# A change to a kernel

A Trainium2 kernel in raw Bass. Each change is traced through the code before it is run; then its result is given, and at the end why.

## The inputs

From the reference program:

~~~python
kernel_name = 'mk_seq_postln_d2_jaxref_r4_4921a9'
~~~

The reference program's inputs, by name, type and shape:

~~~text
L0_attn_x: float32 [8, 512, 256]
L0_attn_conv_w: float32 [3, 256, 4]
L0_attn_conv_b: float32 [3, 256]
L0_attn_wr_w: float32 [3, 256, 256]
L0_attn_wr_b: float32 [3, 256]
L0_attn_wi_w: float32 [3, 256, 256]
L0_attn_wi_b: float32 [3, 256]
L0_attn_log_a: float32 [3, 256]
L0_attn_wo_w: float32 [3, 256, 256]
L0_attn_norm_w: float32 [3, 256]
L0_attn_norm_out_w: float32 [256]
L0_ffn_Wg: float32 [256, 8]
L0_ffn_W1: float32 [8, 256, 512]
L0_ffn_W2: float32 [8, 512, 256]
L1_attn_Wq: float32 [256, 256]
L1_attn_Wk: float32 [256, 256]
L1_attn_Wv: float32 [256, 256]
L1_attn_rel_table: float32 [511, 16]
L1_attn_gamma: float32 [256]
L1_attn_beta: float32 [256]
L1_ffn_router_w: float32 [256, 16]
L1_ffn_router_b: float32 [16]
L1_ffn_w1: float32 [16, 256, 512]
L1_ffn_b1: float32 [16, 512]
L1_ffn_w2: float32 [16, 512, 256]
L1_ffn_b2: float32 [16, 256]
~~~

## The kernel

This version passes the check below. Parts that the changes do not touch are left out, as marked.

~~~python
from contextlib import ExitStack
import numpy as np
import concourse.bass as bass
from concourse import mybir
F32 = mybir.dt.float32
F32R = mybir.dt.float32r
I32 = mybir.dt.int32
ALU = mybir.AluOpType
ACT = mybir.ActivationFunctionType
AX = mybir.AxisListType
P = 128
B, S, D = 8, 512, 256
T = B * S
TILES = T // P
DC = D // P
BANK = 512
LAYERS, TAPS = 3, 4
# ... lines 18 to 21 left out
COL_CONV, COL_CONV_B, COL_R_B, COL_I_B, COL_LOG_A, COL_NORM = 0, TAPS, TAPS + 1, TAPS + 2, TAPS + 3, TAPS + 4
COLS = TAPS + 5
class Stage:
    before = None
    def __init__(self, nc, ctx, tag):
        self.nc, self.ctx, self.tag, self.sems = nc, ctx, tag, []
        self.old, Stage.before = Stage.before, self
# ... lines 29 to 37 left out
    def sb(self, name, shape, dt=F32):
        return self.ctx.enter_context(self.nc.sbuf_tensor(f"{self.tag}_{name}", shape, dt))
    def ps(self, name, shape=(P, BANK), dt=F32):
        return self.ctx.enter_context(self.nc.psum_tensor(f"{self.tag}_{name}", list(shape), dt))
    def sem(self, name):
        sem = self.held.enter_context(self.nc.semaphore(f"{self.tag}_{name}"))
        self.sems.append(sem)
        return sem
# ... lines 46 to 49 left out
        self.eng, self.sem, self.n = eng, sem, 0
    def after(self, ins):
        self.n += 1
        ins.then_inc(self.sem, 1)
        self.eng.wait_ge(self.sem, self.n)
PAIRS = 4
# ... lines 56 to 59 left out
def recurrent_layers(nc, xT, gate_w, cols, h_out):
    with ExitStack() as ctx:
        st = Stage(nc, ctx, "rec")
        H = st.sb("H", [P, DC, B, PAD + S])
        W = st.sb("W", [P, LAYERS, 3, DC, D])
        CV = st.sb("CV", [P, LAYERS, DC, COLS])
        LNA = st.sb("LNA", [P, LAYERS, DC, 4])
# ... lines 67 to 71 left out
        R = st.sb("R", shape)
        I = st.sb("I", shape)
# ... lines 74 to 84 left out
        s_x = [st.sem(f"x_loaded{g}") for g in range(PAIRS)]
        s_w = [st.sem(f"weights_loaded{l}") for l in range(LAYERS)]
# ... lines 87 to 107 left out
        s_dve = st.sem("dve_chain")
# ... lines 109 to 114 left out
        def _(sp):
            for g in range(PAIRS):
                for c in range(DC):
                    sp.dma_start(H[:, c, GB * g:GB * (g + 1), PAD:], xv[:, c, GB * g:GB * (g + 1)]).then_inc(s_x[g], 16)
                if g == 0:
                    sp.dma_start(CV[:].rearrange("p l c k -> p (l c k)"), cols).then_inc(s_cv, 16)
                if g < LAYERS:
                    for m in range(3):
                        sp.dma_start(W[:, g, m], gate_w[g, m].rearrange("(c p) o -> p c o", p=P)).then_inc(s_w[g], 16)
# ... lines 124 to 137 left out
        def _(act):
            own = Chain(act, s_act)
            def conv_start(u):
                l, g = where(u)
                if l == 0:
                    act.wait_ge(s_x[g], 16 * DC)
# ... lines 144 to 148 left out
                for c in range(DC):
                    nc.scalar.activation(XC[u % XCS][:, c], H[:, c, GB * g:GB * (g + 1), PAD:], ACT.Identity,
                                         scale=CV[:, l, c, TAPS - 1:TAPS],
                                         bias=CV[:, l, c, COL_CONV_B:COL_CONV_B + 1]).then_inc(s_conv0, 1)
            def gate(u, m, dst, col):
                l, g = where(u)
                n = 2 * DC * GB * u + DC * GB * m
                for o in range(DC):
                    for b in range(GB):
                        n += 1
                        act.wait_ge(s_gate_mm, n)
                        nc.scalar.activation(dst[:, o, b], gate_ps[(n - 1) % 2][:], ACT.Sigmoid,
                                             bias=CV[:, l, o, col:col + 1]).then_inc(s_gate, 1)
# ... lines 162 to 170 left out
            def squares_of_decay(u):
# ... lines 172 to 175 left out
                for c in range(DC):
                    nc.scalar.activation(A2[u % 2][:, c], R[:, c], ACT.Exp,
                                         scale=LNA[:, l, c, 2:3]).then_inc(s_a2, 1)
# ... lines 179 to 181 left out
            def root(u):
                act.wait_ge(s_v, u + 1)
                own.after(nc.scalar.activation(A2[u % 2][:], A2[u % 2][:], ACT.Ln, scale=-1.0))
                nc.scalar.activation(A2[u % 2][:], A2[u % 2][:], ACT.Exp, scale=0.5).then_inc(s_root, 1)
# ... lines 186 to 193 left out
            def rms(u):
                for b in range(GB):
# ... lines 196 to 200 left out
                    nc.scalar.activation(RS[n % 2][:], RS[n % 2][:], ACT.Exp, scale=-0.5).then_inc(s_rs, 1)
# ... lines 202 to 233 left out
        def _(pe):
            pe.wait_ge(s_const, 5)
            def gate_products(u, first, last):
                l, g = where(u)
                if first == 0:
                    if g == 0:
                        pe.wait_ge(s_w[l], 16 * 3)
# ... lines 241 to 281 left out
        def _(dve):
            own = Chain(dve, s_dve)
            def conv(u):
                l, g = where(u)
                dve.wait_ge(s_conv0, DC * (u + 1))
                for tap in range(TAPS - 1):
                    if tap:
                        dve.wait_ge(s_dve, own.n)
                    for c in range(DC):
# ... lines 291 to 293 left out
                        if tap < TAPS - 2:
                            own.n += 1
                            ins.then_inc(s_dve, 1)
                        else:
                            ins.then_inc(s_conv, 1)
            def decay(u):
                l, g = where(u)
                dve.wait_ge(s_gate, 2 * DC * GB * u + DC * GB)
                for c in range(DC):
                    ins = nc.vector.tensor_scalar(LA[:, c], R[:, c], LNA[:, l, c, 1:2], LOG_MIN_DECAY, ALU.mult, ALU.max)
                    own.n += 1
                    ins.then_inc(s_dve, 1)
                dve.wait_ge(s_dve, own.n)
# ... lines 307 to 311 left out
                nc.vector.tensor_tensor(RT[u % 2][:], M[:, :, :, 1:], M[:, :, :, 0:S], ALU.subtract).then_inc(s_d, 1)
                dve.wait_ge(s_gate, 2 * DC * GB * (u + 1))
                dve.wait_ge(s_conv, DC * (u + 1))
                nc.vector.tensor_tensor(IX[u % 2][:], I[:], XC[u % XCS][:], ALU.mult).then_inc(s_ix, 1)
            def decay_square(u):
                dve.wait_ge(s_a2, DC * (u + 1))
                nc.vector.tensor_scalar(A2[u % 2][:], A2[u % 2][:], 1.0, -1e-6, ALU.subtract, ALU.min).then_inc(s_v, 1)
            def state(u):
# ... lines 320 to 325 left out
                for c in range(DC):
                    for b in range(GB):
                        scan = nc.vector.tensor_tensor_scan(HS[u % 2][:, c, b], RT[u % 2][:, c, b], IX[u % 2][:, c, b],
                                                            0.0, ALU.mult, ALU.add)
                scan.then_inc(s_h, 1)
            def normalise(u):
                l, g = where(u)
                for b in range(GB):
                    n = GB * u + b
                    dve.wait_ge(s_rs, n + 1)
                    for o in range(DC):
                        nc.vector.scalar_tensor_tensor(out=H[:, o, GB * g + b, PAD:], in0=y_ps[b][o][:],
                                                       scalar=CV[:, l, o, COL_NORM:COL_NORM + 1], in1=RS[n % 2][:],
                                                       op0=ALU.mult, op1=ALU.mult).then_inc(s_norm, 1)
# ... lines 340 to 345 left out
            for step in range(UNITS + 1):
                if step < UNITS:
                    decay_square(step)
                if step + 2 < UNITS:
                    conv(step + 2)
                if step < UNITS:
                    state(step)
                if step >= 1:
                    normalise(step - 1)
                if step + 1 < UNITS:
# ... lines 356 to 364 stand in the diff
        X = [st.sb(f"X{k}", [P, QT, D]) for k in range(N)]
        Y = [st.sb(f"Y{k}", [P, QT, D]) for k in range(N)]
# ... lines 367 to 384 stand in the diff
            z_ps = [st.ps(f"z{k}") for k in range(DC)]
        if router is not None:
            E = router.shape[1]
            WG = st.sb("WG", [P, DC, E])
            L_ps = st.ps("L")
# ... lines 390 to 399 stand in the diff
        s_mv1 = st.sem("y_moments")
        s_rstd1 = st.sem("y_rstd")
        s_mv = st.sem("moments")
        s_rstd = st.sem("rstd_ready")
        s_z = st.sem("z_ready")
        s_zt = st.sem("z_transposed")
        s_zc = st.sem("z_transpose_copied")
        s_lg = st.sem("logits_product")
        s_st = [st.sem(f"z_stored{k}") for k in range(N)]
# ... lines 409 to 415 stand in the diff
        def channels(a, q):
            return a.rearrange("(c p) t -> p c t", p=P)[:, :, QT * P * q:QT * P * (q + 1)]
        @block.sync
        def _(sp):
            def load(q):
                if rms_w is not None:
                    if q >= 2:
# ... lines 423 to 445 stand in the diff
                load(q)
# ... lines 447 to 459 stand in the diff
        @block.gpsimd
# ... lines 461 to 478 stand in the diff
                pe.wait_ge(s_yt_in[q % 2], 16 * (q // 2 + 1))
                for pair in range(QT // 2):
                    n = QT // 2 * q + pair
                    if n >= QT:
                        pe.wait_ge(s_y, 2 * (n - QT + 1))
                    for t in range(2):
                        j = 2 * pair + t
                        for c in range(DC):
                            at = t * D + c * P
                            mm = nc.tensor.transpose(y_ps[n % QT][:, at:at + P], YT[q % 2][:, c, j * P:(j + 1) * P], ident[:])
                    mm.then_inc(s_yt, 1)
            def z_transposes(q):
                pe.wait_ge(s_z, QT * (q + 1))
                for c in range(DC):
                    if q >= 1:
                        pe.wait_ge(s_zc, DC * (q - 1) + c + 1)
                    for j in range(QT):
                        mm = nc.tensor.transpose(z_ps[c][:, j * P:(j + 1) * P], Y[q % N][:, j, c * P:(c + 1) * P], ident[:])
# ... lines 497 to 505 left out
            if router is not None:
                pe.wait_ge(s_w, 16 * weights)
            for step in range(GROUPS + T_LAG + 1):
                if rms_w is not None and step < GROUPS:
                    y_transposes(step)
                if transposed and 0 <= step - T_LAG < GROUPS:
                    z_transposes(step - T_LAG)
                if router is not None and step - T_LAG >= 1:
                    logit_products(step - T_LAG - 1)
        @block.scalar
        def _(act):
            own = Chain(act, s_act)
            act.preload_act_table_set("natural_log_exp_and_others")
            act.wait_ge(s_eps, 3)
            def inverse_root(dst, src, bias, scale, done):
                own.after(nc.scalar.activation(dst, src, ACT.Ln, bias=bias, scale=scale))
                nc.scalar.activation(dst, dst, ACT.Exp, scale=-0.5).then_inc(done, 1)
            def first(q):
                k = q % N
                if q >= N and (rms_w is not None or affine is not None):
                    act.wait_ge(s_sum, q - N + 1)
                if rms_w is not None:
                    for j in range(QT):
                        n = QT // 2 * q + j // 2
                        act.wait_ge(s_yt, n + 1)
                        own.after(nc.scalar.activation(junk[:], y_ps[n % QT][:, (j % 2) * D:(j % 2 + 1) * D], ACT.Square,
                                                       accum_out=rstd1[:, k, j]))
                    inverse_root(rstd1[:, k], rstd1[:, k], eps[:, 1:2], 1.0 / D, s_rstd1)
# ... lines 534 to 544 stand in the diff
                if router is not None and q >= 2:
                    act.wait_ge(s_lg, q - 1)
# ... lines 547 to 559 stand in the diff
            def moments(src, stat, out, q, done):
                for j in range(QT):
                    own.n += 1
                    nc.vector.bn_stats(stat[:, q % N, j], src[:, j]).then_inc(s_dve, 1)
                dve.wait_ge(s_dve, own.n)
                for j in range(QT):
                    own.n += 1
                    ins = nc.vector.bn_aggr(out[:, q % N, j], stat[:, q % N, j])
                    if j < QT - 1:
                        ins.then_inc(s_dve, 1)
                own.n -= 1
                dve.wait_ge(s_dve, own.n)
                ins.then_inc(done, 1)
            def y_moments(q):
                dve.wait_ge(s_x[q % N], loads * (q // N + 1))
# ... lines 575 to 585 stand in the diff
                    dve.wait_ge(s_rstd1, q + 1)
                    if q >= N:
                        dve.wait_ge(s_st[k], 16 * (q // N))
                        if transposed:
                            dve.wait_ge(s_zt, DC * (q - N + 1))
# ... lines 591 to 627 stand in the diff
def identity(nc, ident, s_zero):
    with nc.Block() as block:
        @block.gpsimd
        def _(pool):
            nc.gpsimd.memset(ident[:], 0.0).then_inc(s_zero, 1)
            pool.wait_ge(s_zero, 1)
            nc.gpsimd.affine_select(out=ident[:], in_=ident[:], compare_op=ALU.not_equal, fill=1.0, base=0,
                                    pattern=[[-1, P]], channel_multiplier=1)
# ... lines 636 to 640 left out
def constants(nc, C, s):
    with nc.Block() as block:
        @block.gpsimd
        def _(pool):
            nc.gpsimd.iota(C["iota"][:], [[1, C["iota"].shape[1]]], base=0, channel_multiplier=0,
                           allow_small_or_imprecise_dtypes=True)
            nc.gpsimd.iota(C["token"][:], [[P, TILES]], base=1, channel_multiplier=1, allow_small_or_imprecise_dtypes=True)
            nc.gpsimd.memset(C["ones"][:], 1.0).then_inc(s, 1)
            nc.gpsimd.memset(C["below"][:], 1.0).then_inc(s, 1)
            pool.wait_ge(s, 2)
            nc.gpsimd.affine_select(out=C["below"][:], in_=C["below"][:], compare_op=ALU.is_gt, fill=0.0, base=0,
                                    pattern=[[1, P]], channel_multiplier=-1)
BITS = 30
def route(nc, tag, E, K, C, logits, bias, comb_out, TOK, TE, background=(), zeroed=()):
    NT = slot_tiles(E, K)
    CAP = T // E
    with ExitStack() as ctx:
        st = Stage(nc, ctx, tag)
        big = [P, E, TILES]
# ... lines 660 to 668 left out
        LB = st.sb("LB", [P, TILES, E])
        CB = st.sb("CB", [P, TILES, E])
# ... lines 671 to 712 left out
        s_comb = st.sem("weights_ready")
# ... lines 714 to 717 left out
        s_st = st.sem("weights_stored")
        s_dve = st.sem("dve_chain")
        block = ctx.enter_context(nc.Block())
        TURNS = TILES * K // SLOTS_AT_ONCE
        flat = lambda t: t[:].rearrange("p e j -> p (e j)")
        over_j = lambda t: t.unsqueeze(2).to_broadcast(big)
        over_e = lambda t: t.unsqueeze(1).to_broadcast(big)
        @block.sync
        def _(sp):
            if bias is not None:
                sp.dma_start(BI[:], bias.partition_broadcast(P)).then_inc(s_b, 16)
            if zeroed:
                sp.wait_ge(s_zeros, 1)
# ... lines 731 to 739 stand in the diff
        def _(pool):
            if zeroed:
                nc.gpsimd.memset(zeros[:], 0.0).then_inc(s_zeros, 1)
            nc.gpsimd.memset(KEEP[:], 1.0).then_inc(s_set, 1)
            nc.gpsimd.iota(WE[:, :, 0], [[-1, E]], base=E, channel_multiplier=0, allow_small_or_imprecise_dtypes=True).then_inc(s_set, 1)
# ... lines 745 to 757 stand in the diff
            def count(rhs, n):
                step[0] += 1
                pe.wait_ge(s_mask, step[0])
                nc.tensor.matmul(cnt_ps[:, 0:n], C["ones"][:], rhs, start=True, stop=True).then_inc(s_count, 1)
            def ranks(mask):
                step[0] += 1
                pe.wait_ge(s_mask, step[0])
                nc.tensor.matmul(rank_ps[:, 0:E * TILES], C["below"][:], flat(mask), start=True, stop=True)
                nc.tensor.matmul(tot_ps[:, 0:E * TILES], C["ones"][:], flat(mask), start=True, stop=True).then_inc(s_count, 1)
            if K == 1:
                with pe.Fori(0, BITS // 2) as i:
                    pe.wait_ge(s_mask, i + 1)
                    nc.tensor.matmul(cnt_ps[:, 0:3 * E], C["ones"][:], cnt3[:].rearrange("p c e -> p (c e)"),
# ... lines 771 to 775 left out
            def fill(g, half, first=False, last=False):
                pe.wait_ge(s_oh, g + 1)
                for r in range(SLOTS_AT_ONCE):
                    pe.wait_ge(s_loh, g * SLOTS_AT_ONCE + (r + 1))
                    nc.tensor.matmul(tok_ps[:, 0:NT], LOH[half][:, r], HOH[half][:, r],
                                     start=first and r == 0, stop=last and r == SLOTS_AT_ONCE - 1).then_inc(s_free, 1)
            for g in range(2):
                fill(g, g, first=g == 0)
# ... lines 784 to 789 left out
        def _(dve):
            own = Chain(dve, s_dve)
            v = nc.vector
            step = [0]
            def after(ins):
                own.after(ins)
# ... lines 796 to 810 left out
            if bias is not None:
                dve.wait_ge(s_b, 16)
                after(v.tensor_tensor(LB[:], logits[:], BI[:].unsqueeze(1).to_broadcast([P, TILES, E]), ALU.add))
                src = LB
            else:
                src = logits
            after(v.tensor_reduce(m1[:], src[:], AX.X, ALU.max))
            v.tensor_tensor(LB[:], src[:], m1[:].unsqueeze(2).to_broadcast([P, TILES, E]), ALU.subtract).then_inc(s_sub, 1)
# ... lines 819 to 822 left out
            if K == 1:
# ... lines 824 to 826 left out
                with dve.Fori(0, BITS // 2) as i:
                    n0 = own.n
                    v.tensor_tensor(cand[:], thr[:].unsqueeze(1).to_broadcast([P, 3, E]), bits[:], ALU.bitwise_or).then_inc(s_dve, 1)
                    dve.wait_ge(s_dve, i * 7 + (n0 + 1))
                    v.tensor_tensor(A3[:], PR[:].unsqueeze(1).to_broadcast([P, 3, E, TILES]),
                                    cand[:].bitcast(F32).unsqueeze(3).to_broadcast([P, 3, E, TILES]), ALU.is_ge).then_inc(s_dve, 1)
                    dve.wait_ge(s_dve, i * 7 + (n0 + 2))
                    v.tensor_reduce(cnt3[:], A3[:], AX.X, ALU.add).then_inc(s_mask, 1)
                    dve.wait_ge(s_count, i + 1)
                    v.tensor_scalar(need3[:].rearrange("p c e -> p (c e)"), cnt_ps[:, 0:3 * E], float(CAP), None, ALU.is_ge).then_inc(s_dve, 1)
                    dve.wait_ge(s_dve, i * 7 + (n0 + 3))
                    v.tensor_reduce(need[:], need3[:].rearrange("p c e -> p e c"), AX.X, ALU.add).then_inc(s_dve, 1)
                    dve.wait_ge(s_dve, i * 7 + (n0 + 4))
                    v.tensor_tensor(pick[:], need[:], bits[:, 0], ALU.mult).then_inc(s_dve, 1)
                    dve.wait_ge(s_dve, i * 7 + (n0 + 5))
                    v.tensor_tensor(thr[:], thr[:], pick[:], ALU.bitwise_or).then_inc(s_dve, 1)
                    v.tensor_scalar(bits[:], bits[:], 2, None, ALU.logical_shift_right).then_inc(s_dve, 1)
                    dve.wait_ge(s_dve, i * 7 + (n0 + 7))
# ... lines 845 to 861 left out
                v.tensor_tensor(CB[:].rearrange("p j e -> p e j"), OH[0][:], PR[:], ALU.mult).then_inc(s_comb, 1)
            else:
# ... lines 864 to 874 left out
                v.tensor_tensor(CB[:], CB[:], m2[:].unsqueeze(2).to_broadcast([P, TILES, E]), ALU.mult).then_inc(s_comb, 1)
# ... lines 876 to 895 left out
            def one_hots(g, half):
# ... lines 897 to 902 left out
                for r in range(SLOTS_AT_ONCE):
                    k, j = (0, bass.ds(g * SLOTS_AT_ONCE + r, 1)) if K == 1 else (r, bass.ds(g, 1))
                    v.tensor_scalar(LOH[half][:, r], C["iota"][:, 0:P], LO[:, k, j], C["token"][:, j],
                                    ALU.is_equal, ALU.mult).then_inc(s_loh, 1)
# ... lines 907 to 920 left out
def experts(nc, tag, E, K, xe, TOK, TE, W1, W2, w_loaded, ident, outs, biases=None):
    NT = slot_tiles(E, K)
    R = 2 * SLOTS_AT_ONCE
    with ExitStack() as ctx:
        st = Stage(nc, ctx, tag)
# ... lines 926 to 929 left out
        Y = [st.sb(f"Y{r}", [P, D]) for r in range(R)]
# ... lines 931 to 949 left out
        s_y = st.sem("rows_ready")
# ... lines 951 to 953 left out
        def _(sp):
            if biases is not None:
                sp.dma_start(B1[:], biases[0].rearrange("e f -> (e f)").partition_broadcast(P)).then_inc(s_bias, 16)
                sp.dma_start(B2[:], biases[1].rearrange("e f -> (e f)").partition_broadcast(P)).then_inc(s_bias, 16)
        @block.gpsimd
        def _(pool):
# ... lines 960 to 963 left out
            def gather(n):
                if n >= R:
                    pool.wait_ge(s_y, n - R + 1)
# ... lines 967 to 970 left out
            def scatter(n):
                if K > 1 and n >= 2:
                    pool.wait_ge(s_sc[(n - 2) % R], 16 * ((n - 2) // R + 1))
                pool.wait_ge(s_y, n + 1)
                settle()
                nc.gpsimd.indirect_dma_start(out=outs[n % len(outs)], out_offset=bass.IndirectOffsetOnAxis(ap=TOK[:, n:n + 1], axis=0),
                                             in_=Y[n % R][:], in_offset=None, bounds_check=last_token, oob_is_err=False,
                                             compute_op=ALU.add if K > 1 else ALU.bypass).then_inc(s_sc[n % R], 16)
# ... lines 979 to 991 left out
        def _(pe):
# ... lines 993 to 1013 left out
            def rows(n, r, e):
                pe.wait_ge(s_ht, n + 1)
                wait(pe, s_y, n - 1)
# ... lines 1017 to 1043 left out
        def _(act):
# ... lines 1045 to 1057 left out
            def gate(n, r, g):
                e = act.value_load(TE[0:1, bass.ds(n, 1)], min_val=0, max_val=E - 1)
                if biases is None:
                    act.wait_ge(s_y_mm, n + 1)
                    wait(act, s_sc[r], g * 16)
                    src = y_ps[r % 2]
                else:
                    act.wait_ge(s_yb, n + 1)
                    src = Y[r]
                nc.scalar.activation(Y[r][:], src[:], ACT.Copy, scale=XG[r][:, bass.ds(e + D, 1)]).then_inc(s_y, 1)
# ... lines 1068 to 1083 left out
        def _(dve):
            def hidden_bias(n, r):
# ... lines 1086 to 1090 left out
                nc.vector.tensor_tensor(HB[r % 2][:], h_ps[r % 2][:], B1[:, bass.ds(e * F, F)], ALU.add).then_inc(s_hb, 1)
# ... lines 1092 to 1095 left out
            def out_bias(n, r, g):
# ... lines 1097 to 1101 left out
                nc.vector.tensor_tensor(Y[r][:], y_ps[r % 2][:], B2[:, bass.ds(e * D, D)], ALU.add).then_inc(s_yb, 1)
# ... lines 1103 to 1124 left out
def projections(nc, xT, wq, wk, wv, qk, V):
    with ExitStack() as ctx:
        st = Stage(nc, ctx, "prj")
        W = st.sb("W", [P, 3, DC, D])
        X = [st.sb(f"X{k}", [P, DC, S]) for k in range(2)]
# ... lines 1130 to 1133 left out
        s_w = st.sem("weights_loaded")
        s_x = [st.sem(f"x_loaded{k}") for k in range(2)]
# ... lines 1136 to 1140 left out
        s_st = [st.sem(f"qk_stored{k}") for k in range(2)]
# ... lines 1142 to 1144 left out
        def _(sp):
            for m, w in enumerate((wq, wk, wv)):
                sp.dma_start(W[:, m], w.rearrange("(c p) o -> p c o", p=P)).then_inc(s_w, 16)
            def store(b):
                for part, (tile, ready) in enumerate(((HI, s_hi), (LO, s_lo))):
                    sp.wait_ge(ready, NP * (b + 1))
                    for m in range(2):
                        dst = qk[m, part].rearrange("(c p) t -> p c t", p=P)[:, :, b * S:(b + 1) * S]
                        sp.dma_start(dst, tile[b % 2][:, m].bitcast(F32)).then_inc(s_st[b % 2], 16)
            for b in range(B):
# ... lines 1155 to 1157 left out
                sp.dma_start(X[b % 2][:], xT.rearrange("(c p) t -> p c t", p=P)[:, :, b * S:(b + 1) * S]).then_inc(s_x[b % 2], 16)
# ... lines 1159 to 1161 left out
            for k in range(2):
                sp.wait_ge(s_st[k], 64 * B // 2)
# ... lines 1164 to 1168 left out
        def _(pe):
            pe.wait_ge(s_w, 48)
            for b in range(B):
                pe.wait_ge(s_x[b % 2], 16 * (b // 2 + 1))
# ... lines 1173 to 1192 left out
        def _(act):
            for b in range(B):
                if b >= 2:
                    act.wait_ge(s_st[b % 2], 64 * (b // 2))
# ... lines 1197 to 1205 left out
        def _(dve):
            for b in range(B):
                if b >= 2:
                    dve.wait_ge(s_st[b % 2], 64 * (b // 2))
                for n in range(NP):
                    dve.wait_ge(s_hi, NP * b + n + 1)
                    nc.vector.tensor_tensor(LO[b % 2][:, n // DC, n % DC], qk_ps[n][:],
                                            HI[b % 2][:, n // DC, n % DC].bitcast(F32), ALU.subtract).then_inc(s_lo, 1)
def relative_part(nc, rel, V, ident, out, background=()):
    with ExitStack() as ctx:
        st = Stage(nc, ctx, "rel")
# ... lines 1217 to 1219 left out
        OUT = st.sb("OUT", [P, TILES, D])
# ... lines 1221 to 1228 left out
        s_st = st.sem("stored")
        block = ctx.enter_context(nc.Block())
        @block.sync
        def _(sp):
            sp.dma_start(G[:], rel).then_inc(s_g, 16)
            for half in range(2):
                sp.wait_ge(s_c, H // 2 * (half + 1))
                at = slice(half * D // 2, (half + 1) * D // 2)
                sp.dma_start(out.rearrange("(j p) d -> p j d", p=P)[:, :, at], OUT[:, :, at]).then_inc(s_st, 16)
# ... lines 1238 to 1245 stand in the diff
            pe.wait_ge(s_g, 16)
            for h in range(H + 1):
                if h < H:
                    if h >= 2:
                        pe.wait_ge(s_o, h - 1)
                    for kc in range(KC):
                        a0, b0 = 8 * (KC - 1 - kc), H - 1 - h
                        if h == 0:
# ... lines 1254 to 1257 left out
                if h >= 1:
# ... lines 1259 to 1262 left out
                    for qc in range(KC):
                        mm = nc.tensor.transpose(t_ps[g % 2][:, qc * P:(qc + 1) * P], O[g % 2][:, qc * P:(qc + 1) * P], ident[:])
# ... lines 1265 to 1287 left out
def attention(nc, qk, V, ident, rel_out, out):
    with ExitStack() as ctx:
        st = Stage(nc, ctx, "att")
        Q = [st.sb(f"Q{k}", [P, 2, S], F32R) for k in range(STACKS)]
        K = [st.sb(f"K{k}", [P, 2, S], F32R) for k in range(STACKS)]
# ... lines 1293 to 1321 left out
        s_dve = st.sem("dve_chain")
        s_st = [st.dge_sem(f"stored{k}") for k in range(2)]
# ... lines 1324 to 1342 left out
        def tokens(a, b):
            return a.rearrange("(j p) d -> p j d", p=P)[:, KC * b:KC * (b + 1), :]
        @block.sync
        def _(sp):
            for n in range(NGROUPS):
# ... lines 1348 to 1351 left out
                if g == 2:
                    if b >= 2:
                        sp.wait_ge(s_st[b % 2], 16 * (b // 2))
                    sp.dma_start(OUT[b % 2][:], tokens(rel_out, b)).then_inc(s_rel[b % 2], 16)
        @block.gpsimd
        def _(pool):
# ... lines 1358 to 1367 left out
            def add(n):
                b, g = where(n)
                pool.wait_ge(s_tmp, n + 1)
                if g == 0:
                    pool.wait_ge(s_rel[b % 2], 16 * (b // 2 + 1))
                o = OUT[b % 2][:, :, g * HG * DH:(g + 1) * HG * DH]
                nc.gpsimd.tensor_tensor(o, o, TMP[n % 2][:].rearrange("p k h d -> p k (h d)"), ALU.add).then_inc(s_o, 1)
                if g == PER - 1:
                    pool.wait_ge(s_o, n + 1)
                    pool.dma_start(tokens(out, b), OUT[b % 2][:]).then_inc(s_st[b % 2], 16)
# ... lines 1378 to 1383 left out
            for k in range(2):
                pool.wait_ge(s_st[k], 16 * B // 2)
# ... lines 1386 to 1473 left out
        def _(act):
# ... lines 1475 to 1485 left out
            for i in range(TWO):
# ... lines 1487 to 1489 left out
                for kc in range(KC):
                    for half in range(2):
                        act.wait_ge(s_stm, 2 * (i * KC + kc) + half + 1)
                        nc.scalar.activation(PT[n % 2][:, 2 * half + p, kc], st_ps[half][:], ACT.Exp, scale=SCALE).then_inc(s_p, 1)
# ... lines 1494 to 1500 left out
        def _(dve):
            own = Chain(dve, s_dve)
            def maximum(i, qc):
# ... lines 1504 to 1508 left out
                nc.vector.tensor_reduce(MX[n % 2][:, qc, :, p], s_ps[m % 2][:], AX.X, ALU.max).then_inc(s_mx, 1)
            def split(n):
# ... lines 1511 to 1514 left out
                nc.vector.tensor_tensor(MS[n % 2][:, :, :, 1], MX[n % 2][:], MS[n % 2][:, :, :, 0].bitcast(F32),
                                        ALU.subtract).then_inc(s_ms, 1)
            def scale(n):
# ... lines 1518 to 1522 left out
                nc.vector.tensor_tensor(TMP[n % 2][:], x[:, :, :, 0:DH], RC[n % 2][:].to_broadcast([P, KC, HG, DH]),
                                        ALU.mult).then_inc(s_tmp, 1)
# ... lines 1525 to 1546 left out
def expert_loads(W1, W2, w1, w2, E, loaded):
    loads = []
    for e in range(E):
        if W1 is not None:
            loads.append((W1[:, e * W_EXPERT:(e + 1) * W_EXPERT].rearrange("p (c f) -> p c f", c=DC),
                          w1[e].rearrange("(c p) f -> p c f", p=P), loaded))
        if W2 is not None:
            loads.append((W2[:, e * W_EXPERT:(e + 1) * W_EXPERT].rearrange("p (c f) -> p c f", c=FC),
                          w2[e].rearrange("(c p) f -> p c f", p=P), loaded))
    return loads
def two_layers(nc, xT, x, gate_w, cols, norm_out_w, wg0, w1_0, w2_0, wq, wk, wv, rel, gamma, beta,
               router_w, router_b, w1_1, b1, w2_1, b2, out):
    E0, E1, K1 = w1_0.shape[0], w1_1.shape[0], 4
    def dram(name, shape):
        return nc.dram_tensor(name, shape, F32).ap()
    hT = dram("recurrent_T", (D, T))
    x1 = dram("x1", (T, D + E0))
    moe0 = dram("moe0", (T, D))
    x2 = dram("x2", (T, D))
    x2T = dram("x2_T", (D, T))
    qk = dram("qk_pairs", (2, 2, D, T))
    att_rel = dram("attention_bias_part", (T, D))
    att = dram("attention", (T, D))
    x3 = dram("x3", (T, D + E1))
    moe1 = [dram(f"moe1_{k}", (T, D)) for k in range(2)]
    Stage.before = None
    whole = ExitStack()
    s_ident, s_patterns, s_w0, s_w1 = (whole.enter_context(nc.semaphore(name)) for name in (
        "ident_zeroed", "patterns_set", "experts0_loaded", "experts1_loaded"))
    with ExitStack() as ctx:
        def sb(c, name, shape, dt=F32):
            return c.enter_context(nc.sbuf_tensor(name, shape, dt))
        NT0, NT1 = slot_tiles(E0, 1), slot_tiles(E1, K1)
        ident = sb(ctx, "ident", [P, P])
        C = {"iota": sb(ctx, "iota", [P, max(NT0, NT1)]), "token": sb(ctx, "token", [P, TILES]),
             "ones": sb(ctx, "ones", [P, P]), "below": sb(ctx, "below", [P, P])}
        TOK = sb(ctx, "TOK", [P, NT1], I32)
        TE = sb(ctx, "TE", [1, NT1], I32)
        identity(nc, ident, s_ident)
        constants(nc, C, s_patterns)
        recurrent_layers(nc, xT, gate_w, cols, hT)
# ... lines 1588 to 1612 stand in the diff
    import concourse.bacc as _bacc
    from concourse import mybir as _mybir
    from concourse.bass_utils import run_bass_kernel_spmd as _run
    a = {k: _np.asarray(v) for k, v in inputs.items()}
    def channels(name):
        return a[name].reshape(LAYERS, DC, P, -1).transpose(2, 0, 1, 3)
    x = a["L0_attn_x"].reshape(T, D)
    gate_w = _np.stack([a["L0_attn_wr_w"], a["L0_attn_wi_w"], a["L0_attn_wo_w"]], 1).transpose(0, 1, 3, 2)
# ... lines 1621 to 1627 left out
    arrays = {
        "xT": x.T, "x": x, "gate_w": gate_w, "cols": cols.reshape(P, -1), "norm_out_w": a["L0_attn_norm_out_w"],
        "wg0": a["L0_ffn_Wg"], "w1_0": a["L0_ffn_W1"], "w2_0": a["L0_ffn_W2"],
        "wq": a["L1_attn_Wq"], "wk": a["L1_attn_Wk"], "wv": a["L1_attn_Wv"], "rel": rel,
        "gamma": a["L1_attn_gamma"], "beta": a["L1_attn_beta"],
        "router_w": a["L1_ffn_router_w"], "router_b": a["L1_ffn_router_b"],
        "w1_1": a["L1_ffn_w1"], "b1": a["L1_ffn_b1"], "w2_1": a["L1_ffn_w2"], "b2": a["L1_ffn_b2"],
# ... lines 1635 to 1645 left out
~~~

## The check

Each version is built for the chip and then run in the instruction-level simulator with its race detector on. The run must end, and the outputs must be finite and agree with the reference within bounds. A version can fail by a data race, a semaphore race, a deadlock, NaN or inf, wrong values, a read of memory that it has not written, or a refusal by the build. The simulator fills memory that was never written with NaN and refuses most reads of bytes that still belong to an earlier tile.

## Change 1, to the kernel above

~~~diff
--- before.py
+++ after.py
@@ -356,9 +356,10 @@
                     decay(step + 1)
 QT = 4
 GROUPS = TILES // QT
-T_LAG = 3
-def join(nc, tag, x, ys, out, ident, *, yT=None, rms_w=None, affine=None, outT=None, router=None, logits=None, bufs=GROUPS,
-         background=()):
+T_LAG = 2
+AHEAD = 2
+def join(nc, tag, x, ys, outs, ident, *, yT=None, rms_w=None, affine=None, plus=None, outT=None, router=None, logits=None,
+         bufs=GROUPS):
     N = bufs
     with ExitStack() as ctx:
         st = Stage(nc, ctx, tag)
@@ -367,18 +368,19 @@
         stats = st.sb("stats", [P, N, QT, 6])
         mv = st.sb("mv", [P, N, QT, 2])
         rstd = st.sb("rstd", [P, N, QT, 1])
+        shift = st.sb("shift", [P, N, QT, 1])
         eps = st.sb("eps", [P, 3])
         if rms_w is not None or affine is not None:
             stats1 = st.sb("stats1", [P, N, QT, 6])
             mv1 = st.sb("mv1", [P, N, QT, 2])
             rstd1 = st.sb("rstd1", [P, N, QT, 1])
-            WB = st.sb("WB", [P, 2, D])
+            shift1 = st.sb("shift1", [P, N, QT, 1])
+        if rms_w is not None or affine is not None or plus is not None:
+            WB = st.sb("WB", [P, D])
         if rms_w is not None:
             YT = [st.sb(f"YT{k}", [P, DC, QT * P]) for k in range(2)]
             junk = st.sb("junk", [P, D])
             y_ps = [st.ps(f"y{k}") for k in range(QT)]
-        if ys is not None and len(ys) > 1:
-            Y2 = [st.sb(f"Y2{k}", [P, QT, D]) for k in range(N)]
         transposed = outT is not None or router is not None
         if transposed:
             ZT = [st.sb(f"ZT{k}", [P, DC, QT * P]) for k in range(2)]
@@ -390,10 +392,12 @@
         s_x = [st.sem(f"x_loaded{k}") for k in range(N)]
         s_yt_in = [st.sem(f"yT_loaded{k}") for k in range(2)]
         s_w = st.sem("weights_loaded")
-        weights = (rms_w is not None) + 2 * (affine is not None) + (router is not None)
+        weights = (rms_w is not None) + (affine is not None) + (plus is not None) + (router is not None)
         s_eps = st.sem("eps_ready")
-        s_y2 = st.sem("ys_added")
-        s_xb = st.sem("beta_added")
+        s_shift1 = st.sem("y_shift")
+        s_yn = st.sem("y_normalised")
+        s_shift = st.sem("shift_ready")
+        s_plus = st.sem("next_residual_ready")
         s_yt = st.sem("y_transposed")
         s_y = st.sem("y_ready")
         s_sum = st.sem("sum_ready")
@@ -409,7 +413,7 @@
         s_tt = [st.sem(f"zT_stored{k}") for k in range(2)]
         s_act = st.sem("act_chain")
         s_dve = st.sem("dve_chain")
-        loads = 16 * (1 + (len(ys) if ys is not None else 0))
+        loads = 16 * (1 + (ys is not None))
         block = ctx.enter_context(nc.Block())
         def tokens(a, q):
             return a.rearrange("(j p) d -> p j d", p=P)[:, QT * q:QT * (q + 1), :]
@@ -423,23 +427,23 @@
                         sp.wait_ge(s_yt, QT // 2 * (q - 1))
                     sp.dma_start(YT[q % 2][:], channels(yT, q)).then_inc(s_yt_in[q % 2], 16)
                 if q >= N:
-                    sp.wait_ge(s_st[q % N], 16 * (q // N))
+                    sp.wait_ge(s_st[q % N], 16 * len(outs) * (q // N))
                     if transposed:
                         sp.wait_ge(s_zt, DC * (q - N + 1))
                 sp.dma_start(X[q % N][:], tokens(x, q)).then_inc(s_x[q % N], 16)
                 if ys is not None:
-                    for dst, y in zip((Y, Y2)[0:len(ys)] if len(ys) > 1 else (Y,), ys):
-                        sp.dma_start(dst[q % N][:], tokens(y, q)).then_inc(s_x[q % N], 16)
+                    sp.dma_start(Y[q % N][:], tokens(ys, q)).then_inc(s_x[q % N], 16)
             def store_T(q):
                 if outT is not None:
                     sp.wait_ge(s_zc, DC * (q + 1))
                     sp.dma_start(channels(outT, q), ZT[q % 2][:]).then_inc(s_tt[q % 2], 16)
             load(0)
             if rms_w is not None:
-                sp.dma_start(WB[:, 0], rms_w.partition_broadcast(P)).then_inc(s_w, 16)
+                sp.dma_start(WB[:], rms_w.partition_broadcast(P)).then_inc(s_w, 16)
             if affine is not None:
-                sp.dma_start(WB[:, 0], affine[1].partition_broadcast(P)).then_inc(s_w, 16)
-                sp.dma_start(WB[:, 1], affine[2].partition_broadcast(P)).then_inc(s_w, 16)
+                sp.dma_start(WB[:], affine[1].partition_broadcast(P)).then_inc(s_w, 16)
+            if plus is not None:
+                sp.dma_start(WB[:], plus.partition_broadcast(P)).then_inc(s_w, 16)
             if router is not None:
                 sp.dma_start(WG[:], router.rearrange("(c p) e -> p c e", p=P)).then_inc(s_w, 16)
             for q in range(1, N - 1):
@@ -447,13 +451,18 @@
             for q in range(GROUPS):
                 if q + N - 1 < GROUPS:
                     load(q + N - 1)
-                sp.wait_ge(s_z, QT * (q + 1))
-                sp.dma_start(tokens(out, q), Y[q % N][:]).then_inc(s_st[q % N], 16)
+                if plus is not None:
+                    sp.wait_ge(s_plus, q + 1)
+                    sp.dma_start(tokens(outs[0], q), X[q % N][:]).then_inc(s_st[q % N], 16)
+                else:
+                    sp.wait_ge(s_z, QT * (q + 1))
+                    for out in outs:
+                        sp.dma_start(tokens(out, q), Y[q % N][:]).then_inc(s_st[q % N], 16)
                 if q >= 1:
                     store_T(q - 1)
             store_T(GROUPS - 1)
             for k in range(N):
-                sp.wait_ge(s_st[k], 16 * GROUPS // N)
+                sp.wait_ge(s_st[k], 16 * len(outs) * GROUPS // N)
             if outT is not None:
                 for k in range(2):
                     sp.wait_ge(s_tt[k], 16 * GROUPS // 2)
@@ -461,18 +470,7 @@
         def _(pool):
             for k, value in enumerate((LN_EPS, RMS_EPS, affine[0] if affine is not None else LN_EPS)):
                 nc.gpsimd.memset(eps[:, k:k + 1], value).then_inc(s_eps, 1)
-            for dst, src, loaded in background:
-                pool.dma_start(dst, src).then_inc(loaded, 16)
             st.clear_old(pool)
-            if affine is not None:
-                pool.wait_ge(s_w, 16 * weights)
-                for q in range(GROUPS):
-                    pool.wait_ge(s_x[q % N], loads * (q // N + 1))
-                    nc.gpsimd.tensor_tensor(X[q % N][:], X[q % N][:], WB[:, 1:2].to_broadcast([P, QT, D]), ALU.add).then_inc(s_xb, 1)
-            if ys is not None and len(ys) > 1:
-                for q in range(GROUPS):
-                    pool.wait_ge(s_x[q % N], loads * (q // N + 1))
-                    nc.gpsimd.tensor_tensor(Y[q % N][:], Y[q % N][:], Y2[q % N][:], ALU.add).then_inc(s_y2, 1)
         @block.tensor
         def _(pe):
             def y_transposes(q):
@@ -534,11 +532,23 @@
                 if affine is not None:
                     act.wait_ge(s_mv1, q + 1)
                     inverse_root(rstd1[:, k], mv1[:, k, :, 1:2], eps[:, 2:3], 1.0, s_rstd1)
+            def y_normalise(q):
+                k = q % N
+                act.wait_ge(s_shift1, q + 1)
+                for j in range(QT):
+                    nc.scalar.activation(Y[k][:, j], Y[k][:, j], ACT.Identity, scale=rstd1[:, k, j],
+                                         bias=shift1[:, k, j]).then_inc(s_yn, 1)
             def second(q):
                 act.wait_ge(s_mv, q + 1)
                 if q >= N:
                     act.wait_ge(s_z, QT * (q - N + 1))
                 inverse_root(rstd[:, q % N], mv[:, q % N, :, 1:2], eps[:, 0:1], 1.0, s_rstd)
+            def normalise(q):
+                k = q % N
+                act.wait_ge(s_shift, q + 1)
+                for j in range(QT):
+                    nc.scalar.activation(Y[k][:, j], Y[k][:, j], ACT.Identity, scale=rstd[:, k, j],
+                                         bias=shift[:, k, j]).then_inc(s_z, 1)
             def copies(q):
                 if outT is not None and q >= 2:
                     act.wait_ge(s_tt[q % 2], 16 * (q // 2))
@@ -547,13 +557,20 @@
                 for c in range(DC):
                     act.wait_ge(s_zt, DC * q + c + 1)
                     nc.scalar.copy(ZT[q % 2][:, c], z_ps[c][:, 0:QT * P]).then_inc(s_zc, 1)
-            for step in range(GROUPS + T_LAG):
-                if step < GROUPS:
-                    first(step)
-                if 0 <= step - 1 < GROUPS:
-                    second(step - 1)
-                if transposed and step >= T_LAG:
-                    copies(step - T_LAG)
+            for t in range(-AHEAD, GROUPS + T_LAG):
+                if affine is not None:
+                    if 0 <= t + 2 < GROUPS:
+                        first(t + 2)
+                    if 0 <= t + 1 < GROUPS:
+                        y_normalise(t + 1)
+                elif rms_w is not None and 0 <= t + 1 < GROUPS:
+                    first(t + 1)
+                if 0 <= t < GROUPS:
+                    second(t)
+                if 0 <= t - 1 < GROUPS:
+                    normalise(t - 1)
+                if transposed and t >= T_LAG:
+                    copies(t - T_LAG)
         @block.vector
         def _(dve):
             own = Chain(dve, s_dve)
@@ -575,11 +592,11 @@
                 if q >= N:
                     dve.wait_ge(s_rstd1, q - N + 1)
                 moments(Y[q % N], stats1, mv1, q, s_mv1)
+            def minus(out, mean, scale):
+                return nc.vector.scalar_tensor_tensor(out=out, in0=mean, scalar=-1.0, in1=scale, op0=ALU.mult, op1=ALU.mult)
             def add(q):
                 k = q % N
                 dve.wait_ge(s_x[k], loads * (q // N + 1))
-                if ys is not None and len(ys) > 1:
-                    dve.wait_ge(s_y2, q + 1)
                 if q >= N:
                     dve.wait_ge(s_rstd, q - N + 1)
                 if rms_w is not None:
@@ -591,37 +608,41 @@
                     for j in range(QT):
                         n = QT // 2 * q + j // 2
                         nc.vector.scalar_tensor_tensor(out=Y[k][:, j], in0=y_ps[n % QT][:, (j % 2) * D:(j % 2 + 1) * D],
-                                                       scalar=rstd1[:, k, j], in1=WB[:, 0], op0=ALU.mult, op1=ALU.mult).then_inc(s_y, 1)
+                                                       scalar=rstd1[:, k, j], in1=WB[:], op0=ALU.mult, op1=ALU.mult).then_inc(s_y, 1)
                     dve.wait_ge(s_y, QT * (q + 1))
                 if affine is not None:
-                    dve.wait_ge(s_mv1, q + 1)
-                    dve.wait_ge(s_rstd1, q + 1)
-                    for j in range(QT):
-                        own.n += 1
-                        nc.vector.tensor_scalar(Y[k][:, j], Y[k][:, j], mv1[:, k, j, 0:1], rstd1[:, k, j],
-                                                ALU.subtract, ALU.mult).then_inc(s_dve, 1)
-                    dve.wait_ge(s_dve, own.n)
-                    own.after(nc.vector.tensor_tensor(Y[k][:], Y[k][:], WB[:, 0:1].to_broadcast([P, QT, D]), ALU.mult))
-                    dve.wait_ge(s_xb, q + 1)
+                    dve.wait_ge(s_yn, QT * (q + 1))
+                    own.after(nc.vector.tensor_tensor(Y[k][:], Y[k][:], WB[:].unsqueeze(1).to_broadcast([P, QT, D]), ALU.mult))
                 nc.vector.tensor_tensor(Y[k][:], X[k][:], Y[k][:], ALU.add).then_inc(s_sum, 1)
                 dve.wait_ge(s_sum, q + 1)
                 moments(Y[k], stats, mv, q, s_mv)
-            def normalise(q):
+            def y_shift(q):
+                k = q % N
+                dve.wait_ge(s_mv1, q + 1)
+                dve.wait_ge(s_rstd1, q + 1)
+                minus(shift1[:, k], mv1[:, k, :, 0:1], rstd1[:, k]).then_inc(s_shift1, 1)
+            def z_shift(q):
                 k = q % N
                 dve.wait_ge(s_mv, q + 1)
                 dve.wait_ge(s_rstd, q + 1)
-                for j in range(QT):
-                    nc.vector.tensor_scalar(Y[k][:, j], Y[k][:, j], mv[:, k, j, 0:1], rstd[:, k, j],
-                                            ALU.subtract, ALU.mult).then_inc(s_z, 1)
+                minus(shift[:, k], mv[:, k, :, 0:1], rstd[:, k]).then_inc(s_shift, 1)
+            def next_residual(q):
+                dve.wait_ge(s_z, QT * (q + 1))
+                nc.vector.tensor_tensor(X[q % N][:], Y[q % N][:], WB[:].unsqueeze(1).to_broadcast([P, QT, D]), ALU.add).then_inc(s_plus, 1)
             if weights:
                 dve.wait_ge(s_w, 16 * weights)
-            for step in range(GROUPS + 2):
-                if affine is not None and step < GROUPS:
-                    y_moments(step)
-                if 0 <= step - 1 < GROUPS:
-                    add(step - 1)
-                if step >= 2:
-                    normalise(step - 2)
+            for t in range(-AHEAD, GROUPS + AHEAD):
+                if affine is not None:
+                    if 0 <= t + 2 < GROUPS:
+                        y_moments(t + 2)
+                    if 0 <= t + 1 < GROUPS:
+                        y_shift(t + 1)
+                if 0 <= t < GROUPS:
+                    add(t)
+                if 0 <= t - 1 < GROUPS:
+                    z_shift(t - 1)
+                if plus is not None and 0 <= t - 2 < GROUPS:
+                    next_residual(t - 2)
             if router is not None:
                 dve.wait_ge(s_lg, GROUPS)
                 nc.vector.tensor_copy(logits[:].rearrange("p j e -> p (j e)"), L_ps[:, 0:TILES * E]).then_inc(s_dve, 1)
@@ -731,9 +752,8 @@
             for out in zeroed:
                 for j in range(0, TILES, QT):
                     sp.dma_start(out[j * P:(j + QT) * P, :].rearrange("(j p) d -> p j d", p=P), zeros[:]).then_inc(s_clear, 16)
-            sp.wait_ge(s_comb, 1)
-            sp.dma_start(comb_out.rearrange("(j p) e -> p j e", p=P), CB[:]).then_inc(s_st, 16)
-            sp.wait_ge(s_st, 16)
+            for dst, src, loaded in background:
+                sp.dma_start(dst, src).then_inc(loaded, 16)
             if zeroed:
                 sp.wait_ge(s_clear, 16 * TILES // QT * len(zeroed))
         @block.gpsimd
@@ -745,13 +765,14 @@
             nc.gpsimd.memset(onesE[:], 1.0).then_inc(s_set, 1)
             pool.wait_ge(s_set, 1)
             nc.gpsimd.memset(KEEP[:, :, 0:1], 0.0).then_inc(s_set, 1)
-            for dst, src, loaded in background:
-                pool.dma_start(dst, src).then_inc(loaded, 16)
             st.clear_old(pool)
         @block.scalar
         def _(act):
             act.wait_ge(s_sub, 1)
             nc.scalar.activation(LB[:], LB[:], ACT.Exp).then_inc(s_exp, 1)
+            act.wait_ge(s_comb, 1)
+            act.dma_start(comb_out.rearrange("(j p) e -> p j e", p=P), CB[:]).then_inc(s_st, 16)
+            act.wait_ge(s_st, 16)
         @block.tensor
         def _(pe):
             step = [0]
@@ -1238,8 +1259,6 @@
             sp.wait_ge(s_st, 32)
         @block.gpsimd
         def _(pool):
-            for dst, src, loaded in background:
-                pool.dma_start(dst, src).then_inc(loaded, 16)
             st.clear_old(pool)
         @block.tensor
         def _(pe):
@@ -1588,25 +1607,22 @@
         with ExitStack() as layer:
             W1, W2 = (sb(layer, f"W{k}_0", [P, E0 * W_EXPERT]) for k in (1, 2))
             logits = sb(layer, "logits0", [P, TILES, E0])
-            join(nc, "n0", x, None, x1[:, 0:D], ident, yT=hT, rms_w=norm_out_w, router=wg0, logits=logits)
+            join(nc, "n0", x, None, [x1[:, 0:D]], ident, yT=hT, rms_w=norm_out_w, router=wg0, logits=logits)
             route(nc, "r0", E0, 1, C, logits, None, x1[:, D:], TOK[:, 0:NT0], TE[:, 0:NT0],
                   expert_loads(W1, W2, w1_0, w2_0, E0, s_w0))
             experts(nc, "f0", E0, 1, x1, TOK, TE, W1, W2, [(s_w0, 32 * E0)], ident, [moe0])
-        join(nc, "n1", x1[:, 0:D], [moe0], x2, ident, outT=x2T)
+        join(nc, "n1", x1[:, 0:D], moe0, [x2], ident, outT=x2T, plus=beta)
         with ExitStack() as layer:
             V = sb(layer, "V", [P, TILES, H, VW])
             projections(nc, x2T, wq, wk, wv, qk, V)
             relative_part(nc, rel, V, ident, att_rel)
             attention(nc, qk, V, ident, att_rel, att)
+        logits = sb(ctx, "logits1", [P, TILES, E1])
+        join(nc, "n2", x2, att, [x3[:, 0:D], moe1[0]], ident, affine=(1e-3, gamma), router=router_w, logits=logits)
         W1, W2 = (sb(ctx, f"W{k}_1", [P, E1 * W_EXPERT]) for k in (1, 2))
-        with ExitStack() as layer:
-            logits = sb(layer, "logits1", [P, TILES, E1])
-            join(nc, "n2", x2, [att], x3[:, 0:D], ident, affine=(1e-3, gamma, beta), router=router_w, logits=logits,
-                 bufs=GROUPS // 2, background=expert_loads(W1, None, w1_1, w2_1, E1, s_w1))
-            route(nc, "r1", E1, K1, C, logits, router_b, x3[:, D:], TOK, TE,
-                  expert_loads(None, W2, w1_1, w2_1, E1, s_w1), moe1)
+        route(nc, "r1", E1, K1, C, logits, router_b, x3[:, D:], TOK, TE, expert_loads(W1, W2, w1_1, w2_1, E1, s_w1), moe1[1:])
         experts(nc, "f1", E1, K1, x3, TOK, TE, W1, W2, [(s_w1, 32 * E1)], ident, moe1, (b1, b2))
-    join(nc, "n3", x3[:, 0:D], moe1, out, None)
+    join(nc, "n3", moe1[0], moe1[1], [out], None)
     whole.close()
 def kernel(**inputs):
     import numpy as _np
~~~

### Trace

1. Hunks in order.
- `T_LAG` 3 to 2, new `AHEAD = 2`; `join` takes `outs` and `plus`, loses `background`.
- New SBUF `shift`, `shift1`; `WB` becomes `[P, D]`; `Y2` removed.
- `weights` counts one DMA each for `affine` and `plus`; `s_y2`, `s_xb` out; `s_shift1`, `s_yn`, `s_shift`, `s_plus` in.
- `loads` is 16 or 32.
- SP: one `Y` load, `WB` loads, stores to every entry of `outs`, or of `X` after `s_plus`; `s_st` counts scale with `len(outs)`.
- Pool in `join`: background loads and both add loops removed.
- ACT: new `y_normalise`, `normalise`, new loop.
- DVE: `minus`, `y_shift`, `z_shift`, `next_residual`, new loop.
- `route`: background DMAs move to SP, the `CB` store moves to ACT; Pool background loop removed, also in `relative_part`.
- `two_layers`: n1 gets `plus=beta`; n2 runs with `bufs=GROUPS`, stores to `x3` and `moe1[0]`; `W1`, `W2` allocated after n2; r1 zeroes only `moe1[1:]`; n3 adds `moe1[0]` and `moe1[1]`.

2. Sizes. TILES = 32, GROUPS = 8, and every call now has N = 8, so all `q >= N` waits are dead and each group owns its slot. SP loads q = 0, then 1 to 6, then `load(7)` at q = 0. Space in n2: X and Y take 2 × 8 × 4096 bytes = 64 KiB, ZT 8 KiB, and the expert weights are not yet allocated. In r1 only the order of `logits` and the weights changes. No overflow follows from these lines.

3. n0 (`rms_w`, router, `weights` = 2: WB and WG give `s_w` = 32). Is there a cycle with `T_LAG` = 2?
- PE step s: `y_transposes(s)`, `z_transposes(s-2)`, `logit_products(s-3)`. ACT t: `first(t+1)`, `second(t)`, `normalise(t-1)`, `copies(t-2)`. DVE t: `add(t)`, `z_shift(t-1)`.
- `y_transposes(q)` pair n waits `s_y >= 2*(n-3)`; for q = 2 that is 2 and 4, from `add(0)`; in general `add(q-2)`.
- PE step 2: `z_transposes(0)` needs `s_z` = 4 from `normalise(0)` at ACT t = 1. Before it ACT runs `first(2)` (needs `y_transposes(2)`, earlier in PE step 2), and `second(1)` (needs `add(1)`, which needs `first(1)` from ACT t = 0). `z_shift(0)` follows `add(1)` and needs `second(0)`. All are reachable.
- ACT t = 2: `first(3)` needs `y_transposes(3)`, first in PE step 3, behind `z_transposes(0)`, which needs only ACT t = 1. `copies(0)` then finds `s_zt`.
- `z_transposes(1)` waits `s_zc` from `copies(0)` at ACT t = 2, whose `first(3)` is already served. `copies(2)` waits `s_lg >= 1`, from PE step 3.
- End: ACT t runs to 9, `normalise(7)` at 8, `copies(7)` at 9; PE to step 10 gives `logit_products(7)`.
- SP `load(7)` waits `s_yt >= 12` (`y_transposes(5)`), which needs no store. The chain has no cycle.

4. n0 ordering. `normalise` reads `rstd`, written by ACT's own Exp in `second`. The Exp raises `s_rstd`, `z_shift` waits for it and raises `s_shift`, and `act.wait_ge(s_shift, q + 1)` closes the same-engine read. Y is written by the add (`s_sum`, waited on DVE), read by `bn_stats`, and rewritten in place by ACT only after `s_mv` and `s_shift`. `minus` reads `mv` after `dve.wait_ge(s_mv, q + 1)`; the last `bn_aggr` raises it. Value: y·rstd − mean·rstd equals the old formula up to rounding.

5. Operands. `scale=rstd[:, k, j]` and `bias=shift[:, k, j]` are per-partition SBUF pointers, the form of `conv_start`; the Trainium skill, "ScalarE: Activation LUTs", allows both as pointer operands and lists identity as a filler of every table set. `minus` has out, in0, in1 all `[P, 4, 1]` from partition 0. `WB[:].unsqueeze(1).to_broadcast([P, QT, D])` has the shape of `Y[k]`. Each operand fits its engine.

6. n1 (`plus`, `outT`, `weights` = 1, `loads` = 32). `next_residual(q)` waits `s_z >= 4(q+1)`, reads Y while PE also only reads it, and writes X after the add's read, covered by `dve.wait_ge(s_sum, q + 1)`. WB is covered by `s_w >= 16`. DVE t to 9 gives `next_residual(7)`; at DVE t, `next_residual(t-2)` needs `normalise(t-2)` from ACT t−1, which needs `add(t-1)` and `z_shift(t-2)`, both earlier. SP stores X after `s_plus`; `s_st[k]` ends at 16. `x2` holds z + beta, `x2T` holds z from Y. In `two_layers` `x2` is read only by n2 as residual, where the removed Pool add put beta in; the sum is the same.

7. n2 (`affine`, router; WB and WG give 32). DVE t: `y_moments(t+2)`, `y_shift(t+1)`, `add(t)`, `z_shift(t-1)`. ACT t: `first(t+2)`, `y_normalise(t+1)`, `second(t)`, `normalise(t-1)`, `copies(t-2)`. At t = −2: moments(0), first(0). At t = −1: `y_shift(0)` needs `first(0)`, `y_normalise(0)` needs it. `add(t)` waits `s_yn >= 4(t+1)` from ACT t−1. Each wait points to the same or an earlier t on the other engine without looping back. `rstd1` reaches `y_normalise` through `s_rstd1` then `s_shift1`. Two stores per group give `s_st[k]` = 32 = 16·2·8//8, to different DRAM tensors.

8. Expert output. `scatter` with K1 = 4 uses `ALU.add` into `outs[n % 2]`; `moe1[0]` now starts as x3 and `moe1[1]` as zeros (`s_clear` waited at 16·8·1). n3 forms `moe1[0] + moe1[1]` = x3 + both partial sums, as before up to rounding. n2 waits on all `s_st` before it ends, so the seed has landed.

9. `route`, ACT. The DMA reads CB after `s_comb >= 1` and is waited at `s_st >= 16`; ACT is a legal issuing queue for a plain copy. Background loads on SP raise `s_w0`, `s_w1`, 32 per expert as the caller counts; both sides are fp32, so no cast is asked for. These semaphores were raised from Pool before and from SP only now, with no mixing.

10. Do background loads overwrite bytes still in use? In r1 `W1`, `W2` are now allocated after n2 closes, so they may cover n2's X, Y, ZT, WG. In n2 the Y stores are waited on, PE's reads end before `s_lg` = 8, which DVE waits for. The ordering of r1's SP queue behind n2's other engines rests on the block end and `Stage`, whose lines are left out; every stage in this kernel reuses freed SBUF by SP loads at its start. The loads write whole expert slices before `s_w1`.

11. Neighbours in `route` on Pool. The sequence `memset(KEEP)`, `iota`, `memset(onesE)`, `wait_ge(s_set, 1)`, `memset(KEEP[:, :, 0:1])` is unchanged. The removed loop had no waits; `st.clear_old(pool)` now follows the memset directly and clears the previous stage's semaphores, whose waits belong to a closed block; its body is left out. In `join` the removed Pool waits guarded only the removed adds.

12. Weighing. Counts agree in all four calls, the schedule has no cycle with `T_LAG` = 2, and the values are algebraically unchanged. The riskiest new access is ACT's in-place rewrite of Y with `rstd` and `shift` in `normalise`, closed by `act.wait_ge(s_shift, q + 1)` behind `s_mv` and `s_rstd`. Residual risk lies in the weights reusing n2's space and in routing choices shifting through rounding. The version is expected to pass.

Verdict before the run: it passes the check (chance of passing: 80 in 100).

### Result

The version passed the check. It also gave the right result on a Trainium2 chip.

## Why change 1 passed

A near version failed with a data race:

~~~text
RaceCondition: Single-core race (core 0)
WRITE(W1_0) without proper synchronization with prior op WRITE(W1_0) that updates experts0_loaded to 16, but this WRITE only waited on experts0_loaded >= 0. Both are SDMA packets (numbered per (queue, engine) ring, over the whole run, in the order their producers registered them): prior is packets on HWDGE queue of SP (qSPDynamicHW) engines 0,1,2,3,4,5,6,7,8,9,10,11,12,13,14,15 (#52 on engine 0); current is packets on SWDGE queue 0 (qPoolDynamic) engines 0,1,2,3,4,5,6,7,8,9,10,11,12,13,14,15 (#0 on engine 0): different DMA queues, and nothing but a waited semaphore orders packets across queues [cut]
[cut]
~~~

From that version to this one:

~~~diff
--- before.py
+++ after.py
@@ -766,6 +766,4 @@
             pool.wait_ge(s_set, 1)
             nc.gpsimd.memset(KEEP[:, :, 0:1], 0.0).then_inc(s_set, 1)
-            for dst, src, loaded in background:
-                pool.dma_start(dst, src).then_inc(loaded, 16)
             st.clear_old(pool)
         @block.scalar
@@ -1262,6 +1260,4 @@
         @block.gpsimd
         def _(pool):
-            for dst, src, loaded in background:
-                pool.dma_start(dst, src).then_inc(loaded, 16)
             st.clear_old(pool)
         @block.tensor
~~~

The easiest place to break was the move of the expert weight loads in `route` from Pool to SP. The change adds `for dst, src, loaded in background:` with `sp.dma_start(dst, src).then_inc(loaded, 16)` and removes the same loop from Pool, so each slice of `W1` and `W2` has a single writer.

The near version kept `pool.dma_start(dst, src).then_inc(loaded, 16)` after the `KEEP` memset. Every entry of `expert_loads` was issued twice. The message names `WRITE(W1_0)` against a prior `WRITE(W1_0)`, one on `qSPDynamicHW`, one on `qPoolDynamic`, the second having waited only on `experts0_loaded >= 0`. Pool's only wait before that loop is on `s_set`.

The rule comes from the message: nothing but a waited semaphore orders packets across queues. The Trainium skill, "DMA: Bandwidth & Descriptors", agrees: only the completion semaphore orders two DMAs on different queues.

Both copies carry the same bytes, but `s_w0` would climb to 64·E0 against a wait of `32 * E0`, which could be met before every slice has landed (not run). In the original kernel each slice was issued once, by Pool, which protected those lines. With the removal, two DMAs per expert at 16 each give exactly `32 * E0`.

The trace in hindsight. One clause of step 10 is false: not every stage starts with SP loads, since with `biases=None` the SP block of `experts` issues nothing in f0. The other numbered steps hold.

Step 9 decided it: the loads raise `s_w0` and `s_w1` "from SP only now, with no mixing", 32 per expert. It stated the single issuer for the semaphores but did not name the double write of `W1_0` as the risk; step 12 ranked ACT's rewrite of Y first.

Step 10 rested on left-out `Stage` lines and on what other stages do; step 11 on the left-out body of `clear_old`. The pass settles, for the simulator, both the reuse of n2's space by the weights and the routing doubt. The correct chip run shows that one run only.

To carry over. When a DMA loop is moved from one issuing engine to another, check that the old loop is gone, so that each destination has a single writer and the semaphore total still equals the count that is waited on.
